# A change to a kernel

A Trainium2 kernel in raw Bass for eight cores. Each change is traced through the code before it is run; then its result is given, and at the end why.

## The inputs

From the reference program:

~~~python
kernel_name = 'mk_sandwich_d1_jaxref_r8_26dc1e'
~~~

The reference program's inputs, by name, type and shape, before any split over the cores:

~~~text
L0_attn_x: float32 [16, 512, 128]
L0_attn_Wq: float32 [128, 128]
L0_attn_Wk: float32 [128, 128]
L0_attn_Wv: float32 [128, 128]
L0_attn_lambda_params: float32 [4]
L0_attn_g1: float32 [128]
L0_attn_g2: float32 [8]
L0_attn_g3: float32 [128]
L0_attn_W1: float32 [128, 128]
L0_attn_W2: float32 [128, 128]
L0_ffn_w1_w: float32 [512, 128]
L0_ffn_w1_s: float32 [512]
L0_ffn_w2_w: float32 [512, 128]
L0_ffn_w2_s: float32 [512]
L0_ffn_h1_w: float32 [512, 512]
L0_ffn_h1_s: float32 [512]
L0_ffn_h2_w: float32 [512, 512]
L0_ffn_h2_s: float32 [512]
L0_ffn_w3_w: float32 [128, 512]
L0_ffn_w3_s: float32 [128]
~~~

## The kernel

This version passes the check below. Parts that the changes do not touch are left out, as marked.

~~~python
import concourse.bass as bass
from concourse import mybir
from contextlib import ExitStack
def layer_program(nc, x, wqk1, w23, rows, columns, f12_t, h1_t, h2_t, out):
    f32 = mybir.dt.float32
    f32r = mybir.dt.float32r
    ALU = mybir.AluOpType
    ACT = mybir.ActivationFunctionType
    X_AXIS = mybir.AxisListType.X
    TOKENS, E = x.shape
    PT = 128
    TILES = TOKENS // PT
    PAIR = 2
    PAIRS = TILES // PAIR
    PTOK = PAIR * PT
    H = 16
    HD = E // H
    HALF = HD // 2
    DH = h1_t.shape[1]
    NC = DH // PT
    QK = 2 * E
    KV = HD * HD
    KV_RING = 2
    MISC_BANKS = 2
    FFN_BANKS = 3
    W_RING = 4
    EPS = 2.0 ** -23
    LN_EPS = 1e-5
    LAMBDA_INIT = 0.2
    SCALE = (E // 2) ** -0.5
    EXP_AND_LN, GELU_AND_TANH = "natural_log_exp_and_others", "gelu_and_others"
# ... lines 32 to 34 left out
    with ctx:
        def sb(name, shape, dt=f32):
            return ctx.enter_context(nc.sbuf_tensor(name, shape, dt))
        def sem(name):
            return ctx.enter_context(nc.semaphore(name))
# ... lines 40 to 60 left out
        centre = sb("centre", [PT, PT])
        gained_centre = sb("gained_centre", [PT, PT])
        names = ("f12", "h1", "h2")
        w_cols = dict(f12=2 * DH, h1=NC * DH, h2=NC * DH)
        w_full = {n: sb(n + "_full", [PT, w_cols[n]]) for n in names}
        w_hi = {n: sb(n + "_hi", [PT, w_cols[n]], f32r) for n in names}
        w_dram = dict(f12=f12_t, h1=h1_t.rearrange("(k p) o -> p k o", p=PT),
                      h2=h2_t.rearrange("(k p) o -> p k o", p=PT))
        rest_sums = sb("rest_sums", [PT, len(names)])
        rest_sum = sb("rest_sum", [PT, 1])
        rest_total = sb("rest_total", [PT, 1])
        has_rests = sb("has_rests", [PT, 1], mybir.dt.int32)
        xs = sb("xs", [PT, TILES, E])
        norms = ("in", "attn", "mid", "ffn")
        in_parts = sb("in_parts", [PT, TILES, 6])
        in_stats = sb("in_stats", [PT, TILES, 2])
        ln_ss = {n: sb("squares_" + n, [PT, TILES]) for n in norms[1:]}
        ln_rstd = {n: sb("rstd_" + n, [PT, TILES]) for n in norms}
        ln_arg = {n: sb("arg_" + n, [PT, TILES]) for n in norms}
        minus_half = sb("minus_half", [PT, TILES])
        eps_col = sb("eps_col", [PT, 1])
        xn = sb("xn", [PT, TILES, E])
        exp_part = sb("exp_part", [PT, 2, PAIR, QK])
        qkv_sb = sb("qkv_sb", [PT, TILES, 3 * E])
        kv_sb = sb("kv_sb", [PT, TILES, KV])
        kv_prods = sb("kv_prods", [PT, KV_RING, KV * H])
        w_prods = sb("w_prods", [PT, W_RING, H * KV])
        attn_sq = sb("attn_sq", [PT, TILES, E])
        head_ss = sb("head_ss", [PT, TILES, H])
# ... lines 90 to 98 left out
        x1 = sb("x1", [PT, TILES, E])
        x_t = sb("x_t", [E, TOKENS])
        attn_3t = sb("attn_3t", [E, TOKENS])
        mlp_t = x_t
        xn2_hi = sb("xn2_hi", [E, TOKENS], f32r)
        xn2_lo = sb("xn2_lo", [E, TOKENS], f32r)
        layers = ("gate", "h1", "h2")
        act_full = {n: sb(n + "_act", [PT, 2, NC, PTOK]) for n in layers}
        act_hi = {n: sb(n + "_act_hi", [PT, 2, NC, PTOK], f32r) for n in layers[:2]}
        act_lo = {n: sb(n + "_act_lo", [PT, 2, NC, PTOK], f32r) for n in layers[:2]}
        qkv_ps = ctx.enter_context(nc.psum_tensor("qkv_ps", [PT, PAIR, 512], f32))
        attn_ps = ctx.enter_context(nc.psum_tensor("attn_ps", [PT, 512], f32))
        misc_ps = ctx.enter_context(nc.psum_tensor("misc_ps", [PT, MISC_BANKS, 512], f32))
        ffn_ps = ctx.enter_context(nc.psum_tensor("ffn_ps", [PT, FFN_BANKS, 512], f32))
        ffn_banks = [ffn_ps[:, b, :] for b in range(FFN_BANKS)] + [qkv_ps[:, b, :] for b in range(PAIR)]
        def each(name, n):
            return [sem(f"{name}_{i}") for i in range(n)]
        x_loaded = each("x_loaded", PAIRS)
        wqk1_loaded, w23_loaded = sem("wqk1_loaded"), sem("w23_loaded")
        rows_loaded, columns_loaded = sem("rows_loaded"), sem("columns_loaded")
        w_loaded = {n: sem(n + "_loaded") for n in names}
        out_stored = sem("out_stored")
        ident_step = sem("ident_step")
# ... lines 122 to 130 left out
        gained_centre_ready = sem("gained_centre_ready")
        projections_ps = sem("projections_ps")
        projections_ready = sem("projections_ready")
        w3_scaled = sem("w3_scaled")
        w23_sum_ready = sem("w23_sum_ready")
        w23_mean_ready = sem("w23_mean_ready")
        w23_ready = sem("w23_ready")
        w_hi_ready = {n: sem(n + "_hi_ready") for n in names}
        rest_sums_ready = sem("rest_sums_ready")
        rest_sum_ready = sem("rest_sum_ready")
        rest_total_ready = sem("rest_total_ready")
        flag_ready = sem("flag_ready")
        parts_ready = sem("parts_ready")
        stats_ready = {n: sem("stats_ready_" + n) for n in norms}
        arg_ready = {n: sem("arg_ready_" + n) for n in norms}
        small_ready = sem("small_ready")
        rstd_ready = {n: sem("rstd_ready_" + n) for n in norms}
        x_t_ps = sem("x_t_ps")
        x_t_ready = each("x_t_ready", PAIRS)
        qkv_ps_ready = sem("qkv_ps_ready")
# ... lines 151 to 158 left out
        attn_ready = sem("attn_ready")
        attn_sq_ready = sem("attn_sq_ready")
# ... lines 161 to 186 left out
        y_ps = sem("y_ps")
        out_ready = sem("out_ready")
        def tiles(p):
            return range(PAIR * p, PAIR * p + PAIR)
        def pair(p):
            return slice(PAIR * p, PAIR * p + PAIR)
        def columns_of(p):
            return slice(p * PTOK, (p + 1) * PTOK)
        def gate_uses(p):
            return [(what, p, j) for j in range(NC) for what in ("f1", "f2")]
        def hidden_uses(what, p):
            return [(what, p, j) for j in range(NC)]
        MISC_USES = [
            ("projections", 0), ("x_t", 0), ("x_t", 1), ("x_t", 2), ("x_t", 3), ("attn_3t", 0), ("mlp", 0),
            ("block", 0), ("attn_3t", 1), ("mlp", 1), ("block", 1), ("xn2_t", 0), ("attn_3t", 2), ("xn2_t", 1),
            ("mlp", 2), ("block", 2), ("attn_3t", 3), ("mlp", 3), ("xn2_t", 2), ("block", 3), ("xn2_t", 3), ("y", 0),
            ("y", 1), ("y", 2), ("y", 3), ("y_second", PAIRS - 1)]
        FFN_USES = [
            *gate_uses(0), ("f1", 1, 0), ("f2", 1, 0), ("f1", 1, 1), ("h1", 0, 0), ("f2", 1, 1), ("f1", 1, 2),
            ("f2", 1, 2), ("h1", 0, 1), ("h1", 0, 2), ("f1", 1, 3), ("h1", 0, 3), ("f2", 1, 3), ("h2", 0, 0),
            ("h1", 1, 0), ("f1", 2, 0), ("f2", 2, 0), ("f1", 2, 1), ("h2", 0, 1), ("f2", 2, 1), ("h1", 1, 1),
            ("f1", 2, 2), ("h1", 1, 2), ("f2", 2, 2), ("h1", 1, 3), ("f1", 2, 3), ("f2", 2, 3), ("h2", 0, 2),
            ("h2", 1, 0), ("h2", 0, 3), ("f1", 3, 0), ("h1", 2, 0), ("f2", 3, 0), ("f1", 3, 1), ("f2", 3, 1),
# ... lines 210 to 212 left out
            ("h2", 3, 3)]
        def misc_bank(what, p):
            return misc_ps[:, MISC_USES.index((what, p)) % MISC_BANKS, :]
        def y_bank(p, t):
            return misc_bank("y_second" if p == PAIRS - 1 and t % PAIR else "y", p)
        def ffn_bank(what, p, j):
            return ffn_banks[FFN_USES.index((what, p, j)) % len(ffn_banks)][:, :PTOK]
        def wait_misc_bank_read(pe, what, p):
            place = MISC_USES.index((what, p)) - MISC_BANKS
            if place >= 0:
                before, b = MISC_USES[place]
                if before in ("x_t", "attn_3t"):
                    pe.wait_ge(dict(x_t=x_t_ready, attn_3t=attn_3t_ready)[before][b], 1)
                else:
                    pe.wait_ge(dict(projections=projections_ready, mlp=mlp_ready, block=x1_ready, xn2_t=xn2_lo_ready,
                                    y=out_ready)[before], b + 1)
        def wait_ffn_bank_read(pe, what, p, j):
            place = FFN_USES.index((what, p, j)) - len(ffn_banks)
            if place >= 0:
                before, b, j_before = FFN_USES[place]
                reader = dict(f1=silu_ready, f2=full_ready["gate"], h1=full_ready["h1"], h2=full_ready["h2"])[before]
                pe.wait_ge(reader, NC * b + j_before + 1)
            elif place >= FFN_BANKS - len(ffn_banks):
                pe.wait_ge(qkv_ready, PAIRS)
        def take_projections(engine, copy):
            engine.wait_ge(projections_ps, 1)
            bank = misc_bank("projections", 0)
            copy(wqkv_centred[:, 0:QK], bank[:, 0:QK], (1.0 + EPS) ** -0.5)
            copy(wqkv_centred[:, QK:], bank[:, QK:3 * E], (1.0 + EPS) ** -0.5 * SCALE).then_inc(projections_ready, 1)
        def take_kv_products(engine, compute, t):
            p = t // PAIR
            engine.wait_ge(elu_ready, p + 1)
            if t >= KV_RING:
                engine.wait_ge(kv_ready, t - KV_RING + 1)
            k_ap = qkv_sb[:, t, E:QK].rearrange("p (e h) -> p e h", h=H)[:, None, :, :].broadcast_to([PT, HD, HD, H])
            v_ap = qkv_sb[:, t, QK:].rearrange("p (d h) -> p d h", h=H)[:, :, None, :].broadcast_to([PT, HD, HD, H])
            compute.tensor_tensor(kv_prods[:, t % KV_RING, :].rearrange("p (d e h) -> p d e h", d=HD, e=HD),
                                  k_ap, v_ap, ALU.mult).then_inc(kv_prods_ready[t], 1)
        def take_w_products(engine, compute, t):
            engine.wait_ge(kv_ready, t + 1)
            if t >= W_RING:
                engine.wait_ge(attn_ready, t - W_RING + 1)
            q_ap = qkv_sb[:, t, 0:E].rearrange("p (h e) -> p h e", e=HD)[:, :, None, :].broadcast_to([PT, H, HD, HD])
            kv_ap = kv_sb[:, t, :].rearrange("p (d e) -> p d e", d=HD)[:, None, :, :].broadcast_to([PT, H, HD, HD])
            compute.tensor_tensor(w_prods[:, t % W_RING, :].rearrange("p (h d e) -> p h d e", h=H, d=HD),
                                  q_ap, kv_ap, ALU.mult).then_inc(w_prods_ready[t], 1)
        def take_heads(engine, compute, p):
            engine.wait_ge(attn_gained, p + 1)
            engine.wait_ge(head_rstd_ready, p + 1)
            compute.tensor_tensor(attn_2[:, pair(p), :].rearrange("p t (h d) -> p t h d", d=HD),
                                  attn_u[:, pair(p), :].rearrange("p t (h d) -> p t h d", d=HD),
                                  head_rstd[:, pair(p), :, None].broadcast_to([PT, PAIR, H, HD]), ALU.mult
                                  ).then_inc(attn_2_ready[p], 1)
        def take_token_gains(engine, compute, p):
            engine.wait_ge(attn_2_ready[p], 1)
            engine.wait_ge(gains_ready, 2)
            compute.tensor_tensor(attn_2g[:, pair(p), :], attn_2[:, pair(p), :],
                                  token_gain[:, None, :].broadcast_to([PT, PAIR, E]), ALU.mult
                                  ).then_inc(attn_2g_ready[p], 1)
        def take_low(engine, compute, name, p, j):
            engine.wait_ge(hi_ready[name, p % 2][j], p // 2 + 1)
            compute.tensor_tensor(act_lo[name][:, p % 2, j, :], act_full[name][:, p % 2, j, :],
                                  act_hi[name][:, p % 2, j, :].bitcast(f32), ALU.subtract
                                  ).then_inc(lo_ready[name, p % 2][j], 1)
        def must_wait_sums(t, by_dve):
            return t > 0 and ((t - 1) in W_SUMS_ON_DVE) != by_dve
        attn_of_pair = attn_ps[:, 0:PTOK].rearrange("p (t e) -> p t e", e=E)
        def tile_of(bank, t):
            return bank[:, (t % PAIR) * E:(t % PAIR + 1) * E]
        W_SUMS_ON_DVE = (6, 7)
        W_SUMS_ON_PE = [t for t in range(TILES) if t not in W_SUMS_ON_DVE]
        block = ctx.enter_context(nc.Block())
        @block.sync
        def _(sp):
# ... lines 287 to 297 left out
            for p in range(PAIRS):
                sp.wait_ge(out_ready, p + 1)
                sp.dma_start(out_v[:, pair(p), :], x1[:, pair(p), :]).then_inc(out_stored, 16)
            sp.wait_ge(out_stored, 16 * PAIRS)
        @block.gpsimd
        def _(pool):
            def constants():
                nc.gpsimd.memset(ident[:, :], 0.0).then_inc(ident_step, 1)
                pool.wait_ge(ident_step, 1)
                nc.gpsimd.affine_select(out=ident[:, :], in_=ident[:, :], compare_op=ALU.not_equal, fill=1.0, base=0,
                                        pattern=[[-1, PT]], channel_multiplier=1).then_inc(ident_ready, 1)
                pool.wait_ge(ident_ready, 1)
                nc.gpsimd.tensor_scalar(centre[:, :], ident[:, :], -1.0 / E, None, ALU.add).then_inc(centre_ready, 1)
                nc.gpsimd.memset(minus_half[:, :], -0.5).then_inc(small_ready, 1)
                nc.gpsimd.memset(eps_col[:, :], EPS).then_inc(small_ready, 1)
                pool.wait_ge(small_ready, 2)
            def gains():
                pool.wait_ge(rows_loaded, 16)
                nc.gpsimd.tensor_scalar(head_gain[:, :].rearrange("p (h d) -> p h d", d=HD),
                                        g2_row[:, None, :].broadcast_to([PT, H, HD]),
                                        1.0 - LAMBDA_INIT, None, ALU.mult).then_inc(gains_ready, 1)
                nc.gpsimd.tensor_scalar(token_gain[:, :], g3_row, E ** 0.5, None, ALU.mult).then_inc(gains_ready, 1)
            def scales():
                pool.wait_ge(columns_loaded, 16)
                nc.gpsimd.tensor_scalar(half_f1_scale[:, :], f1_scale, 0.5, None, ALU.mult).then_inc(half_scale_ready, 1)
                pool.wait_ge(half_scale_ready, 1)
                nc.gpsimd.tensor_tensor(gate_scale[:, :], half_f1_scale[:, :], f2_scale, ALU.mult
                                        ).then_inc(scales_ready, 1)
            def rstd(name, p):
                pool.wait_ge(stats_ready[name], p + 1)
                eps = LN_EPS * EPS / (1.0 + EPS) if name == "in" else LN_EPS
                if name in ln_ss:
                    nc.gpsimd.tensor_scalar(ln_arg[name][:, pair(p)], ln_ss[name][:, pair(p)], 1.0 / E, eps,
                                            ALU.mult, ALU.add).then_inc(arg_ready[name], 1)
                else:
                    nc.gpsimd.tensor_scalar(ln_arg[name][:, pair(p)], in_stats[:, pair(p), 1], eps, None, ALU.add
                                            ).then_inc(arg_ready[name], 1)
                pool.wait_ge(arg_ready[name], p + 1)
                nc.gpsimd.tensor_tensor(ln_rstd[name][:, pair(p)], ln_arg[name][:, pair(p)], minus_half[:, pair(p)],
                                        ALU.pow).then_inc(rstd_ready[name], 1)
            def token_rstd(p):
                pool.wait_ge(tok_ss_ready, p + 1)
                nc.gpsimd.tensor_scalar(tok_arg[:, pair(p)], tok_ss[:, pair(p)], E * EPS, None, ALU.add
                                        ).then_inc(tok_arg_ready, 1)
                pool.wait_ge(tok_arg_ready, p + 1)
                nc.gpsimd.tensor_tensor(tok_rstd[:, pair(p)], tok_arg[:, pair(p)], minus_half[:, pair(p)], ALU.pow
                                        ).then_inc(tok_rstd_ready, 1)
            def lambda_identity():
                pool.wait_ge(lambda_ready, 1)
                nc.gpsimd.tensor_scalar(lam_ident[:, :], ident[:, :], minus_lambda, None, ALU.mult
                                        ).then_inc(lam_ident_ready, 1)
            def scale_w3():
                pool.wait_ge(w23_loaded, 16)
                nc.gpsimd.tensor_tensor(w23_sb[:, 1:, :], w23_sb[:, 1:, :],
                                        f3_scale_row[:, None, :].broadcast_to([PT, NC, E]), ALU.mult
                                        ).then_inc(w3_scaled, 1)
            def centre_w23():
                pool.wait_ge(w23_sum_ready, 1)
                nc.gpsimd.tensor_scalar(w23_mean[:, :], w23_sum[:, :], 1.0 / E, None, ALU.mult).then_inc(w23_mean_ready, 1)
                pool.wait_ge(w23_mean_ready, 1)
                nc.gpsimd.tensor_tensor(w23_centred[:, :, :], w23_sb[:, :, :],
                                        w23_mean[:, :, None].broadcast_to([PT, 1 + NC, E]), ALU.subtract
                                        ).then_inc(w23_ready, 1)
            def flag():
                pool.wait_ge(rest_sums_ready, len(names))
                nc.gpsimd.tensor_tensor(rest_sum[:, :], rest_sums[:, 0:1], rest_sums[:, 1:2], ALU.add
                                        ).then_inc(rest_sum_ready, 1)
                pool.wait_ge(rest_sum_ready, 1)
                nc.gpsimd.tensor_tensor(rest_sum[:, :], rest_sum[:, :], rest_sums[:, 2:3], ALU.add
                                        ).then_inc(rest_sum_ready, 1)
                pool.wait_ge(rest_sum_ready, 2)
                nc.gpsimd.partition_all_reduce(rest_total[:, :], rest_sum[:, :], PT, bass.bass_isa.ReduceOp.add
                                               ).then_inc(rest_total_ready, 1)
                pool.wait_ge(rest_total_ready, 1)
                nc.gpsimd.tensor_scalar(has_rests[:, :], rest_total[:, :], 0.0, None, ALU.is_gt).then_inc(flag_ready, 1)
            def kv_products(t):
                take_kv_products(pool, nc.gpsimd, t)
            def w_products(t):
                take_w_products(pool, nc.gpsimd, t)
            def heads(p):
                take_heads(pool, nc.gpsimd, p)
            def token_gains(p):
                take_token_gains(pool, nc.gpsimd, p)
            def low(name, p, j):
                take_low(pool, nc.gpsimd, name, p, j)
            constants(); gains(); rstd("in", 0); scale_w3(); rstd("in", 1); lambda_identity(); centre_w23()
            rstd("in", 2); scales(); kv_products(1); w_products(0); kv_products(3); rstd("in", 3); w_products(2)
            kv_products(5); flag(); token_gains(0); token_rstd(0); kv_products(6); w_products(5); token_gains(1)
            token_rstd(1); rstd("attn", 0); w_products(7); rstd("mid", 0); rstd("attn", 1); token_rstd(2)
            rstd("mid", 1); token_gains(3); token_rstd(3); low("gate", 0, 0); low("gate", 0, 1); low("gate", 0, 2)
            rstd("attn", 2); low("gate", 1, 0); rstd("mid", 2); low("h1", 0, 1); low("h1", 0, 2); low("gate", 1, 3)
            rstd("attn", 3); low("gate", 2, 0); rstd("mid", 3); low("h1", 1, 1); low("h1", 1, 2); low("gate", 2, 2)
            low("h1", 1, 3); low("gate", 2, 3); low("gate", 3, 0); rstd("ffn", 0); low("h1", 2, 1); low("h1", 2, 2)
            low("gate", 3, 1); rstd("ffn", 1); low("h1", 3, 0); low("h1", 3, 1); low("h1", 3, 2); low("h1", 3, 3)
            rstd("ffn", 2); rstd("ffn", 3)
        @block.scalar
        def _(act):
            def lambda_exp():
                act.wait_ge(lam_step, 1)
                nc.scalar.activation(lam_work[:, 2:4], lam_work[:, 0:2], ACT.Exp).then_inc(lam_exp, 1)
            def weights_high(k):
                n = names[k]
                act.wait_ge(w_loaded[n], 16)
                nc.scalar.activation(w_hi[n][:, :], w_full[n][:, :], ACT.Copy).then_inc(w_hi_ready[n], 1)
            def rests(k):
                n = names[k]
                low_halves = w_full[n][:, :].bitcast(mybir.dt.uint16)[:, 0::2]
                act.wait_ge(w_loaded[n], 16)
                if k > 0:
                    act.wait_ge(rest_sums_ready, k)
                nc.scalar.activation(act_full["h2"][:, :, :, :].rearrange("p i c s -> p (i c s)")[:, 0:w_cols[n]],
                                     low_halves, ACT.Copy, accum_out=rest_sums[:, k:k + 1]).then_inc(rest_sums_ready, 1)
            def copy_projections():
                take_projections(act, lambda to, ps, factor: nc.scalar.activation(to, ps, ACT.Copy, scale=factor))
            def copy_x_t(p):
                act.wait_ge(x_t_ps, p + 1)
                nc.scalar.activation(x_t[:, columns_of(p)], misc_bank("x_t", p)[:, 0:PTOK], ACT.Copy
                                     ).then_inc(x_t_ready[p], 1)
# ... lines 416 to 431 left out
            def squares(p):
                act.wait_ge(attn_ready, PAIR * p + PAIR)
                nc.scalar.activation(attn_sq[:, pair(p), :], attn_of_pair, ACT.Square).then_inc(attn_sq_ready, 1)
            def load_table(functions):
                nc.scalar.preload_act_table_set(functions)
            def head_rstd_of(p):
                if p == 0:
                    act.wait_ge(small_ready, 2)
                act.wait_ge(head_ss_ready, p + 1)
                nc.scalar.activation(head_ln[:, pair(p), :], head_ss[:, pair(p), :], ACT.Ln, bias=eps_col[:, 0:1],
                                     scale=1.0 / HD).then_inc(head_ln_ready, 1)
                act.wait_ge(head_ln_ready, p + 1)
                nc.scalar.activation(head_rstd[:, pair(p), :], head_ln[:, pair(p), :], ACT.Exp, scale=-0.5
                                     ).then_inc(head_rstd_ready, 1)
            def token_squares(p):
                act.wait_ge(attn_2_ready[p], 1)
                for t in tiles(p):
                    last = nc.scalar.activation(attn_u[:, t, :], attn_2[:, t, :], ACT.Square, accum_out=tok_ss[:, t:t + 1])
                last.then_inc(tok_ss_ready, 1)
            def copy_attn_3t(p):
                act.wait_ge(attn_3t_ps, p + 1)
                nc.scalar.activation(attn_3t[:, columns_of(p)], misc_bank("attn_3t", p)[:, 0:PTOK], ACT.Copy
                                     ).then_inc(attn_3t_ready[p], 1)
            def mlp_gelu(p):
                act.wait_ge(mlp_ps, p + 1)
                nc.scalar.activation(mlp_t[:, columns_of(p)], misc_bank("mlp", p)[:, 0:PTOK], ACT.Gelu
                                     ).then_inc(mlp_ready, 1)
            def xn2_high(p):
                act.wait_ge(xn2_t_ps, p + 1)
                nc.scalar.activation(xn2_hi[:, columns_of(p)], misc_bank("xn2_t", p)[:, 0:PTOK], ACT.Copy
                                     ).then_inc(xn2_hi_ready[p], 1)
            def block_squares(p):
                act.wait_ge(block_ps, p + 1)
                for t in tiles(p):
                    last = nc.scalar.activation(attn_sq[:, t, :], tile_of(misc_bank("block", p), t), ACT.Square,
                                                accum_out=ln_ss["attn"][:, t:t + 1])
                last.then_inc(stats_ready["attn"], 1)
# ... lines 469 to 488 left out
            def high(name, p, j):
                act.wait_ge(full_ready[name], NC * p + j + 1)
                nc.scalar.activation(act_hi[name][:, p % 2, j, :], act_full[name][:, p % 2, j, :], ACT.Copy
                                     ).then_inc(hi_ready[name, p % 2][j], 1)
# ... lines 493 to 522 left out
        def _(dve):
            def gain_centre():
                dve.wait_ge(centre_ready, 1)
                dve.wait_ge(columns_loaded, 16)
                nc.vector.tensor_scalar(gained_centre[:, :], centre[:, :], g1_col, None, ALU.mult
                                        ).then_inc(gained_centre_ready, 1)
            def copy_projections():
                take_projections(dve, lambda to, ps, factor: nc.vector.tensor_scalar(to, ps, factor, None, ALU.mult))
            def lambda_products():
                dve.wait_ge(rows_loaded, 16)
                nc.vector.tensor_tensor(lam_work[:, 0:2], lam_sb[:, 0:4:2], lam_sb[:, 1:4:2], ALU.mult
                                        ).then_inc(lam_step, 1)
# ... lines 535 to 541 left out
            def weights_high(k):
                n = names[k]
                dve.wait_ge(w_loaded[n], 16)
                nc.vector.tensor_copy(w_hi[n][:, :], w_full[n][:, :]).then_inc(w_hi_ready[n], 1)
            def copy_x_t(p):
                dve.wait_ge(x_t_ps, p + 1)
                nc.vector.tensor_copy(x_t[:, columns_of(p)], misc_bank("x_t", p)[:, 0:PTOK]).then_inc(x_t_ready[p], 1)
            def xn2_high(p):
                dve.wait_ge(xn2_t_ps, p + 1)
                nc.vector.tensor_copy(xn2_hi[:, columns_of(p)], misc_bank("xn2_t", p)[:, 0:PTOK]
                                      ).then_inc(xn2_hi_ready[p], 1)
            def copy_attn_3t(p):
                dve.wait_ge(attn_3t_ps, p + 1)
                nc.vector.tensor_copy(attn_3t[:, columns_of(p)], misc_bank("attn_3t", p)[:, 0:PTOK]
                                      ).then_inc(attn_3t_ready[p], 1)
            def w23_sum_of():
                dve.wait_ge(w3_scaled, 1)
                nc.vector.tensor_reduce(w23_sum[:, :], w23_sb[:, :, :], X_AXIS, ALU.add).then_inc(w23_sum_ready, 1)
            def statistics_in(p):
                dve.wait_ge(x_loaded[p], 16)
                for t in tiles(p):
                    last = nc.vector.bn_stats(in_parts[:, t, :], xs[:, t, :])
                last.then_inc(parts_ready, 1)
                dve.wait_ge(parts_ready, p + 1)
                for t in tiles(p):
                    last = nc.vector.bn_aggr(in_stats[:, t, :], in_parts[:, t, :])
                last.then_inc(stats_ready["in"], 1)
            def elu(p):
                dve.wait_ge(exp_ready, p + 1)
                qk = qkv_sb[:, pair(p), 0:QK]
                nc.vector.scalar_tensor_tensor(qk, exp_part[:, p % 2, :, :], -1.0, qk, ALU.add, ALU.max
                                               ).then_inc(elu_ready, 1)
            def kv_products(t):
                take_kv_products(dve, nc.vector, t)
            def kv_sums(t):
                dve.wait_ge(kv_prods_ready[t], 1)
                sums = nc.vector.tensor_reduce(kv_sb[:, t, :], kv_prods[:, t % KV_RING, :].rearrange("p (g h) -> p g h", h=H),
                                               X_AXIS, ALU.add)
                if t not in W_SUMS_ON_DVE:
                    sums.then_inc(kv_ready, 1)
                else:
                    sums.then_inc(kv_summed, 1)
                    dve.wait_ge(kv_summed, W_SUMS_ON_DVE.index(t) + 1)
                    dve.wait_ge(lambda_ready, 1)
                    half = kv_sb[:, t, :].rearrange("p (d e) -> p d e", e=HD)[:, :, HALF:]
                    nc.vector.tensor_scalar(half, half, minus_lambda, None, ALU.mult).then_inc(kv_ready, 1)
            def w_products(t):
                take_w_products(dve, nc.vector, t)
            def w_sums(t):
                if must_wait_sums(t, True):
                    dve.wait_ge(attn_ready, t)
                if t >= PAIR and t % PAIR == 0:
                    dve.wait_ge(attn_gained, t // PAIR)
                dve.wait_ge(w_prods_ready[t], 1)
                nc.vector.tensor_reduce(tile_of(attn_ps, t), w_prods[:, t % W_RING, :].rearrange("p (g e) -> p g e", e=HD),
                                        X_AXIS, ALU.add).then_inc(attn_ready, 1)
            def head_sums(p):
                dve.wait_ge(attn_sq_ready, p + 1)
                nc.vector.tensor_reduce(head_ss[:, pair(p), :],
                                        attn_sq[:, pair(p), :].rearrange("p t (h d) -> p t h d", d=HD), X_AXIS, ALU.add
                                        ).then_inc(head_ss_ready, 1)
            def gain_heads(p):
                if p == 0:
                    dve.wait_ge(gains_ready, 2)
                dve.wait_ge(attn_sq_ready, p + 1)
                nc.vector.tensor_tensor(attn_u[:, pair(p), :], attn_of_pair,
                                        head_gain[:, None, :].broadcast_to([PT, PAIR, E]), ALU.mult
                                        ).then_inc(attn_gained, 1)
            def heads(p):
                take_heads(dve, nc.vector, p)
            def token_gains(p):
                take_token_gains(dve, nc.vector, p)
            def tokens(p):
                dve.wait_ge(tok_rstd_ready, p + 1)
                dve.wait_ge(attn_2g_ready[p], 1)
                for t in tiles(p):
                    last = nc.vector.scalar_tensor_tensor(attn_3[:, t, :], attn_2g[:, t, :], tok_rstd[:, t:t + 1],
                                                          attn_2[:, t, :], ALU.mult, ALU.add)
                last.then_inc(attn_3_ready, 1)
            def block_residual(p):
                dve.wait_ge(rstd_ready["attn"], p + 1)
                bank = misc_bank("block", p)
                for t in tiles(p):
                    last = nc.vector.scalar_tensor_tensor(x1[:, t, :], tile_of(bank, t),
                                                          ln_rstd["attn"][:, t:t + 1], xs[:, t, :], ALU.mult, ALU.add)
                last.then_inc(x1_ready, 1)
            def normalise_mid(p):
                dve.wait_ge(rstd_ready["mid"], p + 1)
                for t in tiles(p):
                    last = nc.vector.tensor_scalar(xn[:, t, :], x1[:, t, :], in_stats[:, t, 0:1],
                                                   ln_rstd["mid"][:, t:t + 1], ALU.subtract, ALU.mult)
                last.then_inc(xn2_ready, 1)
            def xn2_low(p):
                dve.wait_ge(xn2_hi_ready[p], 1)
                nc.vector.tensor_tensor(xn2_lo[:, columns_of(p)], misc_bank("xn2_t", p)[:, 0:PTOK],
                                        xn2_hi[:, columns_of(p)].bitcast(f32), ALU.subtract).then_inc(xn2_lo_ready, 1)
            def silu(p, j):
                dve.wait_ge(tanh_ready, NC * p + j + 1)
                chunk = act_full["gate"][:, p % 2, j, :]
                nc.vector.scalar_tensor_tensor(chunk, chunk, 1.0, ffn_bank("f1", p, j), ALU.add, ALU.mult
                                               ).then_inc(silu_ready, 1)
# ... lines 643 to 648 left out
            def high(name, p, j):
                dve.wait_ge(full_ready[name], NC * p + j + 1)
                nc.vector.tensor_copy(act_hi[name][:, p % 2, j, :], act_full[name][:, p % 2, j, :]
                                      ).then_inc(hi_ready[name, p % 2][j], 1)
            def low(name, p, j):
                take_low(dve, nc.vector, name, p, j)
            def final(p):
                dve.wait_ge(rstd_ready["ffn"], p + 1)
                for t in tiles(p):
                    last = nc.vector.scalar_tensor_tensor(x1[:, t, :], tile_of(y_bank(p, t), t),
                                                          ln_rstd["ffn"][:, t:t + 1], x1[:, t, :], ALU.mult, ALU.add)
                last.then_inc(out_ready, 1)
            gain_centre(); statistics_in(0); lambda_products(); statistics_in(1); lambda_sum(); copy_x_t(0)
            copy_x_t(1); w23_sum_of(); statistics_in(2); weights_high(0); statistics_in(3); copy_x_t(3); elu(0)
            kv_products(0); kv_sums(0); kv_sums(1); elu(1); w_products(1); kv_products(2); kv_sums(2); elu(2)
            kv_sums(3); kv_products(4); head_sums(0); gain_heads(0); w_products(3); heads(0); kv_sums(4); elu(3)
            kv_sums(5); tokens(0); head_sums(1); gain_heads(1); w_products(4); kv_sums(6); heads(1); w_products(6)
            kv_products(7); tokens(1); kv_sums(7); block_residual(0); gain_heads(2); head_sums(2); w_sums(6)
            w_sums(7); normalise_mid(0); heads(2); head_sums(3); xn2_high(0); block_residual(1); xn2_low(0)
            gain_heads(3); token_gains(2); heads(3); tokens(2); normalise_mid(1); copy_attn_3t(2); silu(0, 0)
            gate(0, 0); silu(0, 1); xn2_low(1); silu(0, 2); gate(0, 1); gate(0, 2); silu(0, 3); high("gate", 0, 2)
            gate(0, 3); tokens(3); silu(1, 0); low("gate", 0, 3); gate(1, 0); silu(1, 1); block_residual(2)
            silu(1, 2); gate(1, 1); gate(1, 2); high("gate", 1, 1); high("h1", 0, 0); low("gate", 1, 1)
            low("gate", 1, 2); normalise_mid(2); low("h1", 0, 0); high("h1", 0, 2); silu(1, 3); gate(1, 3); xn2_low(2)
            low("h1", 0, 3); silu(2, 0); gate(2, 0); block_residual(3); high("gate", 2, 0); silu(2, 1)
            low("h1", 1, 0); gate(2, 1); high("gate", 2, 1); low("gate", 2, 1); normalise_mid(3); silu(2, 2)
# ... lines 675 to 678 left out
            high("h1", 3, 2); high("h1", 3, 3); final(2); final(3)
        @block.tensor
        def _(pe):
            pe.wait_ge(ident_ready, 1)
            def keep_clock(times):
                for _ in range(times):
                    nc.tensor.matmul(ffn_ps[:, FFN_BANKS - 1, 0:PT], ident[:, :], ident[:, :], start=True, stop=True)
            def transposes(bank, source, p):
                for t in tiles(p):
                    last = nc.tensor.transpose(bank[:, (t % PAIR) * PT:(t % PAIR + 1) * PT], source[:, t, :], ident[:, :])
                return last
            def centre_projections():
                wait_misc_bank_read(pe, "projections", 0)
                pe.wait_ge(wqk1_loaded, 16)
                pe.wait_ge(gained_centre_ready, 1)
                nc.tensor.matmul(misc_bank("projections", 0)[:, 0:3 * E], gained_centre[:, :], wqkv, start=True, stop=True
                                 ).then_inc(projections_ps, 1)
            def transpose_x(p):
                wait_misc_bank_read(pe, "x_t", p)
                pe.wait_ge(x_loaded[p], 16)
                transposes(misc_bank("x_t", p), xs, p).then_inc(x_t_ps, 1)
            def qkv(p):
                if p == 0:
                    pe.wait_ge(projections_ready, 1)
                else:
                    pe.wait_ge(qkv_ready, p)
                pe.wait_ge(x_t_ready[p], 1)
                for t in tiles(p):
                    last = nc.tensor.matmul(qkv_ps[:, t % PAIR, 0:3 * E], x_t[:, t * PT:(t + 1) * PT], wqkv_centred[:, :],
                                            start=True, stop=True)
                last.then_inc(qkv_ps_ready, 1)
            def w_sums(t):
                if t == W_SUMS_ON_PE[0]:
                    pe.wait_ge(lam_ident_ready, 1)
                if must_wait_sums(t, False):
                    pe.wait_ge(attn_ready, t)
                if t >= PAIR and t % PAIR == 0:
                    pe.wait_ge(attn_gained, t // PAIR)
                pe.wait_ge(w_prods_ready[t], 1)
                parts = w_prods[:, t % W_RING, :].rearrange("p (g e) -> p e g", e=HD)
                for e in range(HD):
                    last = nc.tensor.matmul(tile_of(attn_ps, t), (ident if e < HALF else lam_ident)[:, :], parts[:, e, :],
                                            start=(e == 0), stop=(e == HD - 1))
                last.then_inc(attn_ready, 1)
            def transpose_attn_3(p):
                wait_misc_bank_read(pe, "attn_3t", p)
                pe.wait_ge(attn_3_ready, p + 1)
                transposes(misc_bank("attn_3t", p), attn_3, p).then_inc(attn_3t_ps, 1)
            def mlp_up(p):
                wait_misc_bank_read(pe, "mlp", p)
                pe.wait_ge(attn_3t_ready[p], 1)
                nc.tensor.matmul(misc_bank("mlp", p)[:, 0:PTOK], w1, attn_3t[:, columns_of(p)], start=True, stop=True
                                 ).then_inc(mlp_ps, 1)
            def mlp_down(p):
                wait_misc_bank_read(pe, "block", p)
                if p == 0:
                    pe.wait_ge(centre_ready, 1)
                    pe.wait_ge(w23_ready, 1)
                pe.wait_ge(mlp_ready, p + 1)
                for t in tiles(p):
                    to = tile_of(misc_bank("block", p), t)
                    token = slice(t * PT, (t + 1) * PT)
                    nc.tensor.matmul(to, attn_3t[:, token], centre[:, :], start=True, stop=False)
                    last = nc.tensor.matmul(to, mlp_t[:, token], w23_centred[:, 0, :], start=False, stop=True)
                last.then_inc(block_ps, 1)
            def transpose_xn2(p):
                wait_misc_bank_read(pe, "xn2_t", p)
                pe.wait_ge(xn2_ready, p + 1)
                transposes(misc_bank("xn2_t", p), xn, p).then_inc(xn2_t_ps, 1)
            def up_chunk(what, p, j, exact):
                wait_ffn_bank_read(pe, what, p, j)
# ... lines 750 to 761 left out
            def gate_chunks(p, exact):
                for j in range(NC):
                    up_chunk("f1", p, j, exact)
                    up_chunk("f2", p, j, exact)
# ... lines 766 to 786 left out
            def hidden_start(what, p, exact):
                hidden_parts(what, p, 0, range(NC // 2), exact)
            def hidden_chunk(what, p, j, exact):
                hidden_parts(what, p, j, range(NC // 2 if j == 0 else 0, NC), exact)
            def hidden_chunks(what, p, exact):
                for j in range(NC):
                    hidden_chunk(what, p, j, exact)
            def down_parts(p, t, sources):
                to, token = tile_of(y_bank(p, t), t), slice((t % PAIR) * PT, (t % PAIR + 1) * PT)
                for k in sources:
                    pe.wait_ge(full_ready["h2"], NC * p + k + 1)
                    last = nc.tensor.matmul(to, act_full["h2"][:, p % 2, k, token], w23_centred[:, 1 + k, :],
                                            start=(k == 0), stop=(k == NC - 1))
                return last
            def tiles_started(p):
                return tiles(p) if p == PAIRS - 1 else tiles(p)[:1]
# ... lines 803 to 805 left out
                    wait_misc_bank_read(pe, "y_second", p)
                for t in tiles_started(p):
                    down_parts(p, t, range(NC - 1))
            def down(p):
                for t in tiles(p):
                    last = down_parts(p, t, range(NC - 1 if t in tiles_started(p) else 0, NC))
                last.then_inc(y_ps, 1)
            keep_clock(5); centre_projections(); transpose_x(0); keep_clock(1); transpose_x(1); qkv(0); transpose_x(2)
            transpose_x(3); keep_clock(2); qkv(1); keep_clock(4); qkv(2); keep_clock(10); qkv(3); w_sums(0); w_sums(1)
            keep_clock(9); w_sums(2); w_sums(3); keep_clock(4); transpose_attn_3(0); keep_clock(4); mlp_up(0)
            w_sums(4); mlp_down(0); w_sums(5); keep_clock(1); transpose_attn_3(1); keep_clock(1); mlp_up(1)
            keep_clock(1); mlp_down(1); keep_clock(7); transpose_xn2(0)
            def with_ffn(exact):
                keep_clock(6); up_chunk("f1", 0, 0, exact); keep_clock(2); up_chunk("f2", 0, 0, exact)
                transpose_attn_3(2); up_chunk("f1", 0, 1, exact); up_chunk("f2", 0, 1, exact); transpose_xn2(1)
                up_chunk("f1", 0, 2, exact); mlp_up(2); up_chunk("f2", 0, 2, exact); up_chunk("f1", 0, 3, exact)
                up_chunk("f2", 0, 3, exact); mlp_down(2); up_chunk("f1", 1, 0, exact); up_chunk("f2", 1, 0, exact)
                up_chunk("f1", 1, 1, exact); hidden_start("h1", 0, exact); up_chunk("f2", 1, 1, exact)
                transpose_attn_3(3); up_chunk("f1", 1, 2, exact); hidden_chunk("h1", 0, 0, exact)
                up_chunk("f2", 1, 2, exact); hidden_chunk("h1", 0, 1, exact); mlp_up(3)
                hidden_chunk("h1", 0, 2, exact); up_chunk("f1", 1, 3, exact); hidden_chunk("h1", 0, 3, exact)
                up_chunk("f2", 1, 3, exact); transpose_xn2(2); hidden_start("h2", 0, exact); mlp_down(3)
                hidden_start("h1", 1, exact); up_chunk("f1", 2, 0, exact); hidden_chunk("h2", 0, 0, exact)
                up_chunk("f2", 2, 0, exact); hidden_chunk("h1", 1, 0, exact); up_chunk("f1", 2, 1, exact)
                hidden_chunk("h2", 0, 1, exact); up_chunk("f2", 2, 1, exact); hidden_chunk("h1", 1, 1, exact)
                up_chunk("f1", 2, 2, exact); hidden_chunk("h1", 1, 2, exact); up_chunk("f2", 2, 2, exact)
                hidden_chunk("h1", 1, 3, exact); up_chunk("f1", 2, 3, exact); transpose_xn2(3)
                up_chunk("f2", 2, 3, exact); hidden_chunk("h2", 0, 2, exact); hidden_start("h2", 1, exact)
                hidden_chunk("h2", 0, 3, exact); up_chunk("f1", 3, 0, exact); hidden_start("h1", 2, exact)
                up_chunk("f2", 3, 0, exact); hidden_chunk("h2", 1, 0, exact); hidden_chunk("h1", 2, 0, exact)
                down_start(0); up_chunk("f1", 3, 1, exact); down(0); up_chunk("f2", 3, 1, exact)
                hidden_chunk("h1", 2, 1, exact); up_chunk("f1", 3, 2, exact); hidden_chunk("h1", 2, 2, exact)
                up_chunk("f2", 3, 2, exact); hidden_chunk("h1", 2, 3, exact); hidden_chunk("h2", 1, 1, exact)
                up_chunk("f1", 3, 3, exact); hidden_chunk("h2", 1, 2, exact); up_chunk("f2", 3, 3, exact)
                hidden_chunk("h2", 1, 3, exact); down_start(1); hidden_start("h1", 3, exact); down(1)
                hidden_chunk("h1", 3, 0, exact); hidden_start("h2", 2, exact); hidden_chunk("h1", 3, 1, exact)
                hidden_chunk("h2", 2, 0, exact); hidden_chunk("h1", 3, 2, exact); hidden_chunk("h2", 2, 1, exact)
                hidden_chunk("h1", 3, 3, exact); hidden_chunk("h2", 2, 2, exact); hidden_start("h2", 3, exact)
                hidden_chunk("h2", 2, 3, exact); down_start(2); hidden_chunk("h2", 3, 0, exact); down(2)
                hidden_chunk("h2", 3, 1, exact); hidden_chunk("h2", 3, 2, exact); hidden_chunk("h2", 3, 3, exact)
                down_start(3); down(3)
            pe.wait_ge(flag_ready, 1)
            rests = pe.value_load(has_rests[0:1, 0:1], min_val=0, max_val=1)
            with pe.If(rests == 0):
# ... lines 850 to 852 left out
def kernel(**inputs):
# ... lines 854 to 857 left out
    cores, heads, dim = 8, 16, 8
    a = {k.removeprefix("L0_"): np.asarray(v) for k, v in inputs.items()}
    def by_component(w):
        return w.reshape(heads, dim, -1).transpose(1, 0, 2).reshape(heads * dim, -1)
# ... lines 862 to 875 left out
    args = [nc.dram_tensor(name, v.shape, mb.dt.from_np(v.dtype), kind="ExternalInput").ap()
            for name, v in feeds[0].items()]
    args.append(nc.dram_tensor("out", shares.shape[1:], mb.dt.from_np(np.dtype("float32")), kind="ExternalOutput").ap())
# ... lines 879 to 882 left out
~~~

## The check

Each version is built for the chip and then run in the instruction-level simulator with its race detector on. The run must end, and the outputs must be finite and agree with the reference within bounds. A version can fail by a data race, a semaphore race, a deadlock, NaN or inf, wrong values, a read of memory that it has not written, or a refusal by the build. The simulator fills memory that was never written with NaN and refuses most reads of bytes that still belong to an earlier tile.

## Change 1, to the kernel above

~~~diff
--- before.py
+++ after.py
@@ -67,9 +67,8 @@
         w_dram = dict(f12=f12_t, h1=h1_t.rearrange("(k p) o -> p k o", p=PT),
                       h2=h2_t.rearrange("(k p) o -> p k o", p=PT))
         rest_sums = sb("rest_sums", [PT, len(names)])
-        rest_sum = sb("rest_sum", [PT, 1])
-        rest_total = sb("rest_total", [PT, 1])
-        has_rests = sb("has_rests", [PT, 1], mybir.dt.int32)
+        ones_col = sb("ones_col", [PT, 1])
+        has_rests = sb("has_rests", [1, 1], mybir.dt.int32)
         xs = sb("xs", [PT, TILES, E])
         norms = ("in", "attn", "mid", "ffn")
         in_parts = sb("in_parts", [PT, TILES, 6])
@@ -137,8 +136,7 @@
         w23_ready = sem("w23_ready")
         w_hi_ready = {n: sem(n + "_hi_ready") for n in names}
         rest_sums_ready = sem("rest_sums_ready")
-        rest_sum_ready = sem("rest_sum_ready")
-        rest_total_ready = sem("rest_total_ready")
+        rest_total_ps = sem("rest_total_ps")
         flag_ready = sem("flag_ready")
         parts_ready = sem("parts_ready")
         stats_ready = {n: sem("stats_ready_" + n) for n in norms}
@@ -197,7 +195,7 @@
         def hidden_uses(what, p):
             return [(what, p, j) for j in range(NC)]
         MISC_USES = [
-            ("projections", 0), ("x_t", 0), ("x_t", 1), ("x_t", 2), ("x_t", 3), ("attn_3t", 0), ("mlp", 0),
+            ("projections", 0), ("x_t", 0), ("x_t", 1), ("x_t", 2), ("x_t", 3), ("rests", 0), ("attn_3t", 0), ("mlp", 0),
             ("block", 0), ("attn_3t", 1), ("mlp", 1), ("block", 1), ("xn2_t", 0), ("attn_3t", 2), ("xn2_t", 1),
             ("mlp", 2), ("block", 2), ("attn_3t", 3), ("mlp", 3), ("xn2_t", 2), ("block", 3), ("xn2_t", 3), ("y", 0),
             ("y", 1), ("y", 2), ("y", 3), ("y_second", PAIRS - 1)]
@@ -225,7 +223,7 @@
                     pe.wait_ge(dict(x_t=x_t_ready, attn_3t=attn_3t_ready)[before][b], 1)
                 else:
                     pe.wait_ge(dict(projections=projections_ready, mlp=mlp_ready, block=x1_ready, xn2_t=xn2_lo_ready,
-                                    y=out_ready)[before], b + 1)
+                                    y=out_ready, rests=flag_ready)[before], b + 1)
         def wait_ffn_bank_read(pe, what, p, j):
             place = FFN_USES.index((what, p, j)) - len(ffn_banks)
             if place >= 0:
@@ -252,9 +250,9 @@
             engine.wait_ge(kv_ready, t + 1)
             if t >= W_RING:
                 engine.wait_ge(attn_ready, t - W_RING + 1)
-            q_ap = qkv_sb[:, t, 0:E].rearrange("p (h e) -> p h e", e=HD)[:, :, None, :].broadcast_to([PT, H, HD, HD])
-            kv_ap = kv_sb[:, t, :].rearrange("p (d e) -> p d e", d=HD)[:, None, :, :].broadcast_to([PT, H, HD, HD])
-            compute.tensor_tensor(w_prods[:, t % W_RING, :].rearrange("p (h d e) -> p h d e", h=H, d=HD),
+            q_ap = qkv_sb[:, t, 0:E].rearrange("p (h e) -> p e h", e=HD)[:, :, :, None].broadcast_to([PT, HD, H, HD])
+            kv_ap = kv_sb[:, t, :].rearrange("p (d e) -> p e d", d=HD)[:, :, None, :].broadcast_to([PT, HD, H, HD])
+            compute.tensor_tensor(w_prods[:, t % W_RING, :].rearrange("p (e h d) -> p e h d", e=HD, h=H),
                                   q_ap, kv_ap, ALU.mult).then_inc(w_prods_ready[t], 1)
         def take_heads(engine, compute, p):
             engine.wait_ge(attn_gained, p + 1)
@@ -310,7 +308,8 @@
                 nc.gpsimd.tensor_scalar(centre[:, :], ident[:, :], -1.0 / E, None, ALU.add).then_inc(centre_ready, 1)
                 nc.gpsimd.memset(minus_half[:, :], -0.5).then_inc(small_ready, 1)
                 nc.gpsimd.memset(eps_col[:, :], EPS).then_inc(small_ready, 1)
-                pool.wait_ge(small_ready, 2)
+                nc.gpsimd.memset(ones_col[:, :], 1.0).then_inc(small_ready, 1)
+                pool.wait_ge(small_ready, 3)
             def gains():
                 pool.wait_ge(rows_loaded, 16)
                 nc.gpsimd.tensor_scalar(head_gain[:, :].rearrange("p (h d) -> p h d", d=HD),
@@ -358,18 +357,6 @@
                 nc.gpsimd.tensor_tensor(w23_centred[:, :, :], w23_sb[:, :, :],
                                         w23_mean[:, :, None].broadcast_to([PT, 1 + NC, E]), ALU.subtract
                                         ).then_inc(w23_ready, 1)
-            def flag():
-                pool.wait_ge(rest_sums_ready, len(names))
-                nc.gpsimd.tensor_tensor(rest_sum[:, :], rest_sums[:, 0:1], rest_sums[:, 1:2], ALU.add
-                                        ).then_inc(rest_sum_ready, 1)
-                pool.wait_ge(rest_sum_ready, 1)
-                nc.gpsimd.tensor_tensor(rest_sum[:, :], rest_sum[:, :], rest_sums[:, 2:3], ALU.add
-                                        ).then_inc(rest_sum_ready, 1)
-                pool.wait_ge(rest_sum_ready, 2)
-                nc.gpsimd.partition_all_reduce(rest_total[:, :], rest_sum[:, :], PT, bass.bass_isa.ReduceOp.add
-                                               ).then_inc(rest_total_ready, 1)
-                pool.wait_ge(rest_total_ready, 1)
-                nc.gpsimd.tensor_scalar(has_rests[:, :], rest_total[:, :], 0.0, None, ALU.is_gt).then_inc(flag_ready, 1)
             def kv_products(t):
                 take_kv_products(pool, nc.gpsimd, t)
             def w_products(t):
@@ -382,7 +369,7 @@
                 take_low(pool, nc.gpsimd, name, p, j)
             constants(); gains(); rstd("in", 0); scale_w3(); rstd("in", 1); lambda_identity(); centre_w23()
             rstd("in", 2); scales(); kv_products(1); w_products(0); kv_products(3); rstd("in", 3); w_products(2)
-            kv_products(5); flag(); token_gains(0); token_rstd(0); kv_products(6); w_products(5); token_gains(1)
+            kv_products(5); token_gains(0); token_rstd(0); kv_products(6); w_products(5); token_gains(1)
             token_rstd(1); rstd("attn", 0); w_products(7); rstd("mid", 0); rstd("attn", 1); token_rstd(2)
             rstd("mid", 1); token_gains(3); token_rstd(3); low("gate", 0, 0); low("gate", 0, 1); low("gate", 0, 2)
             rstd("attn", 2); low("gate", 1, 0); rstd("mid", 2); low("h1", 0, 1); low("h1", 0, 2); low("gate", 1, 3)
@@ -587,13 +574,16 @@
                     nc.vector.tensor_scalar(half, half, minus_lambda, None, ALU.mult).then_inc(kv_ready, 1)
             def w_products(t):
                 take_w_products(dve, nc.vector, t)
+            def flag():
+                dve.wait_ge(rest_total_ps, 1)
+                nc.vector.tensor_scalar(has_rests[:, :], misc_bank("rests", 0)[0:1, 0:1], 0.0, None, ALU.is_gt).then_inc(flag_ready, 1)
             def w_sums(t):
                 if must_wait_sums(t, True):
                     dve.wait_ge(attn_ready, t)
                 if t >= PAIR and t % PAIR == 0:
                     dve.wait_ge(attn_gained, t // PAIR)
                 dve.wait_ge(w_prods_ready[t], 1)
-                nc.vector.tensor_reduce(tile_of(attn_ps, t), w_prods[:, t % W_RING, :].rearrange("p (g e) -> p g e", e=HD),
+                nc.vector.tensor_reduce(tile_of(attn_ps, t), w_prods[:, t % W_RING, :].rearrange("p (e g) -> p g e", e=HD),
                                         X_AXIS, ALU.add).then_inc(attn_ready, 1)
             def head_sums(p):
                 dve.wait_ge(attn_sq_ready, p + 1)
@@ -662,7 +652,7 @@
             copy_x_t(1); w23_sum_of(); statistics_in(2); weights_high(0); statistics_in(3); copy_x_t(3); elu(0)
             kv_products(0); kv_sums(0); kv_sums(1); elu(1); w_products(1); kv_products(2); kv_sums(2); elu(2)
             kv_sums(3); kv_products(4); head_sums(0); gain_heads(0); w_products(3); heads(0); kv_sums(4); elu(3)
-            kv_sums(5); tokens(0); head_sums(1); gain_heads(1); w_products(4); kv_sums(6); heads(1); w_products(6)
+            kv_sums(5); flag(); tokens(0); head_sums(1); gain_heads(1); w_products(4); kv_sums(6); heads(1); w_products(6)
             kv_products(7); tokens(1); kv_sums(7); block_residual(0); gain_heads(2); head_sums(2); w_sums(6)
             w_sums(7); normalise_mid(0); heads(2); head_sums(3); xn2_high(0); block_residual(1); xn2_low(0)
             gain_heads(3); token_gains(2); heads(3); tokens(2); normalise_mid(1); copy_attn_3t(2); silu(0, 0)
@@ -715,11 +705,19 @@
                 if t >= PAIR and t % PAIR == 0:
                     pe.wait_ge(attn_gained, t // PAIR)
                 pe.wait_ge(w_prods_ready[t], 1)
-                parts = w_prods[:, t % W_RING, :].rearrange("p (g e) -> p e g", e=HD)
+                parts = w_prods[:, t % W_RING, :].rearrange("p (e g) -> p e g", e=HD)
                 for e in range(HD):
                     last = nc.tensor.matmul(tile_of(attn_ps, t), (ident if e < HALF else lam_ident)[:, :], parts[:, e, :],
                                             start=(e == 0), stop=(e == HD - 1))
                 last.then_inc(attn_ready, 1)
+            def total_rests():
+                wait_misc_bank_read(pe, "rests", 0)
+                pe.wait_ge(small_ready, 3)
+                for k in range(len(names)):
+                    pe.wait_ge(rest_sums_ready, k + 1)
+                    last = nc.tensor.matmul(misc_bank("rests", 0)[0:1, 0:1], ones_col[:, :], rest_sums[:, k:k + 1], start=(k == 0),
+                                            stop=(k == len(names) - 1))
+                last.then_inc(rest_total_ps, 1)
             def transpose_attn_3(p):
                 wait_misc_bank_read(pe, "attn_3t", p)
                 pe.wait_ge(attn_3_ready, p + 1)
@@ -812,7 +810,7 @@
                 last.then_inc(y_ps, 1)
             keep_clock(5); centre_projections(); transpose_x(0); keep_clock(1); transpose_x(1); qkv(0); transpose_x(2)
             transpose_x(3); keep_clock(2); qkv(1); keep_clock(4); qkv(2); keep_clock(10); qkv(3); w_sums(0); w_sums(1)
-            keep_clock(9); w_sums(2); w_sums(3); keep_clock(4); transpose_attn_3(0); keep_clock(4); mlp_up(0)
+            total_rests(); keep_clock(9); w_sums(2); w_sums(3); keep_clock(4); transpose_attn_3(0); keep_clock(4); mlp_up(0)
             w_sums(4); mlp_down(0); w_sums(5); keep_clock(1); transpose_attn_3(1); keep_clock(1); mlp_up(1)
             keep_clock(1); mlp_down(1); keep_clock(7); transpose_xn2(0)
             def with_ffn(exact):
~~~

### Trace

1. The hunks in order.
 - SBUF: `rest_sum`, `rest_total` go; `ones_col` [128,1] arrives; `has_rests` becomes [1,1] int32.
 - Semaphores: `rest_sum_ready`, `rest_total_ready` go; `rest_total_ps` arrives.
 - `MISC_USES` gains `("rests", 0)` at index 5.
 - `wait_misc_bank_read` maps `rests` to `flag_ready`.
 - `take_w_products` stores `w_prods` as (e h d), formerly (h d e).
 - `constants()` adds a third `small_ready` increment and waits for 3.
 - Pool's `flag()` and its call go; DVE gets `flag()` between `kv_sums(5)` and `tokens(0)`.
 - DVE and PE `w_sums` read the new layout.
 - PE gets `total_rests()` after `w_sums(1)`.

2. Allocation. SBUF loses two [128,1] fp32 tensors and gains one, so there is no growth. `has_rests` is read only as `has_rests[0:1, 0:1]` by `value_load`, inside [1,1]. The removed names appear in printed code only in the removed lines. `rest_sums` is still written by ACT's `rests(k)`.

3. Misc bank rotation. The new indices are: projections 0, x_t 1 to 4, rests 5, attn_3t(0) 6, mlp(0) 7, block(0) 8, attn_3t(1) 9, and so on to y(0) 22, y(3) 25, y_second 26. Rests lies in bank 1. Its predecessor is index 3, `("x_t", 2)`, so PE waits for `x_t_ready[2]` ≥ 1. attn_3t(0) in bank 0 now waits for index 4, `x_t_ready[3]`. mlp(0) in bank 1 waits for index 5: `flag_ready` ≥ 0+1, which DVE's `flag()` gives once. From block(0) on, each use keeps its old predecessor; only parity flips. Middle: xn2_t(1) is 14, predecessor xn2_t(0) at 12, wait `xn2_lo_ready` ≥ 1. Last: y_second 26, predecessor y(2) at 24, wait `out_ready` ≥ 3; y(3) is 25, predecessor y(1), wait 2. y(3) and y_second still occupy different banks. Printed readers obtain banks through `misc_bank`, so the flip reaches them too.

4. Does PE issue in list order? `transpose_x(3)`, then `total_rests()`, then `transpose_attn_3(0)`, then `mlp_up(0)`: indices 4, 5, 6, 7. It matches.

5. The new matmuls. The stationary operand is `ones_col` [128,1], the moving one `rest_sums[:, k:k+1]` [128,1], both fp32 in SBUF; the output is fp32 [1,1] at partition 0 of bank 1. K=128, M=1, N=1: shapes agree, and the output sits inside one bank. `start=(k == 0)` clears the bits over the bank's first quadrant, and k=1, 2 add. By the Trainium skill's PSUM page, another first-matmul in the same bank and quadrant would break the group. `keep_clock` writes `ffn_ps`, a different tensor, and comes afterwards. Could a live partial sum or unread data lie in bank 1? The last occupant, x_t(2), has been copied out under the wait of step 3.

6. Who writes the operands first? `ones_col` is written by Pool's memset, the third `small_ready` increment; PE waits for 3. `rest_sums[:, k]` is written by ACT with the accumulator output, its increment on that instruction; ACT waits `rest_sums_ready` ≥ k before column k, and PE waits for k+1. Three increments, three thresholds, one writer. While PE reads column 0, ACT may write column 1: disjoint bytes.

7. Is ACT's remaining `act.wait_ge(small_ready, 2)` now ambiguous? Three Pool memsets increment: `minus_half`, `eps_col`, `ones_col`. ACT needs `eps_col`, the second. The Trainium skill's GPSIMD page says consecutive Pool instructions are no barrier between cores, yet completion requires all eight cores, and each core reaches N+1 only after its share of N. Hence the third cannot complete before the second, and value 2 means the first two. The users of `minus_half` are on Pool behind the wait for 3. No other engine increments this semaphore.

8. DVE `flag()`: input PSUM [1,1] fp32, a single tensor input, output int32 in SBUF, `is_gt` 0.0 gives 0 or 1. DVE may read PSUM. It waits `rest_total_ps` ≥ 1, attached to the third matmul; matmuls complete in order. The next PE write to bank 1, mlp(0), waits for `flag_ready`. No other engine reads that bank then. The low halves are unsigned, so no sums cancel, and positive stays positive. PE's `value_load` follows `pe.wait_ge(flag_ready, 1)`.

9. The w_prods layout. `q_ap[p,e,h,d] = q[h,e]`: rearranged to p e h, then a new last axis broadcast to HD=8. `kv_ap[p,e,h,d] = kv[d,e]`: p e d with a new axis at h, broadcast to 16. The output splits 1024 as e=8, h=16, d=8. Element (e,h,d) sits at 128e + 8h + d. PE's `parts[:, e, :]` of (e g) covers 128e to 128e+127, g = 8h+d, which is the column order of `tile_of(attn_ps, t)`. First e=0 reads 0..127; e=4 reads 512..639 with `lam_ident`; e=7 reads 896..1023. The DVE reduction views the same block as p g e, step 128 over e, summing e. For t=6, 7, `kv_sb` has e ≥ HALF scaled by `minus_lambda` beforehand, and its (d e) layout is unchanged. Both producers share one function, so Pool's and DVE's tiles have one layout. Every operand has the partition dim plus three free dims.

10. Removed Pool block: did a later access rely on its wait? Pool's next calls, `token_gains(0)` and `token_rstd(0)`, carry waits on `attn_2_ready[0]`, `gains_ready`, `tok_ss_ready`. The scratch written by `rests` in `act_full["h2"]` is finished before `flag_ready` through ACT → PE → DVE, so PE's FFN section still comes after it.

11. Is there a cycle? DVE `flag()` needs PE through `w_sums(1)`, which needs Pool `w_products(0)`, DVE `w_products(1)` and the qkv stages: all earlier on DVE. ACT must also deliver three `rests` without first needing attn_ready ≥ 4 (from `squares(1)`), since `w_sums(2)` and `w_sums(3)` follow `total_rests()`. ACT's call order is in the left-out lines 493 to 522. The old order constrains it: Pool's `flag()` preceded `token_gains(0)`, on which `tokens(0)` and hence `copy_attn_3t(0)` depend, so the third `rests` already precedes that copy. Likewise `head_rstd_of(1)` needs `head_sums(1)`, behind `tokens(0)`. `squares(0)`, `head_rstd_of(0)` and `token_squares(0)` need only work before DVE's `flag()` and PE's `total_rests()`. Only a `squares(1)` ahead of the third `rests` would close a cycle; the printed lines do not show one.

12. Weighing. Layout, bank rotation, operand legality and semaphore thresholds all close. The riskiest new access is the fp32 rests group in misc bank 1, closed by `x_t_ready[2]` before it and `rests=flag_ready` after it. The residual doubt is ACT's unseen order in step 11. The forecast is a pass.

Verdict before the run: it passes the check (chance of passing: 87 in 100).

### Result

The version passed the check. It also gave the right result on a Trainium2 chip.

## Why change 1 passed

A near version failed with a data race:

~~~text
PsumBankConflict: PSUM bank conflict (core 0): Activation READ(attn_ps) and the earlier PE WRITE(attn_ps) both use PSUM bank 2, partitions 0-31, and nothing orders them: the earlier instruction is PE instruction #58 and engine Activation is only synchronized with PE instructions through #55.
Prior Instruction I-975 :  PE Matmult wait:S[rest_sums_ready]>=3 out=[dt.float32@attn_ps_set+511:[[512, 1], [1, 1]]] in=[dt.float32@rest_sums_set+2:[[3, 128], [1, 1]], dt.float32@ones_col_set:[[1, 128], [1, 1]]] start_tensor_calc=False stop_tensor_calc=True tile_size=(128, 32) tile_position=(0, 0)  update:S[rest_total_ps]++1
[cut]
~~~

From that version to this one:

~~~diff
--- before.py
+++ after.py
@@ -109,5 +109,4 @@
         attn_ps = ctx.enter_context(nc.psum_tensor("attn_ps", [PT, 512], f32))
         misc_ps = ctx.enter_context(nc.psum_tensor("misc_ps", [PT, MISC_BANKS, 512], f32))
-        rest_total = attn_ps[0:1, 2 * PTOK - 1:2 * PTOK]
         ffn_ps = ctx.enter_context(nc.psum_tensor("ffn_ps", [PT, FFN_BANKS, 512], f32))
         ffn_banks = [ffn_ps[:, b, :] for b in range(FFN_BANKS)] + [qkv_ps[:, b, :] for b in range(PAIR)]
@@ -197,5 +196,5 @@
             return [(what, p, j) for j in range(NC)]
         MISC_USES = [
-            ("projections", 0), ("x_t", 0), ("x_t", 1), ("x_t", 2), ("x_t", 3), ("attn_3t", 0), ("mlp", 0),
+            ("projections", 0), ("x_t", 0), ("x_t", 1), ("x_t", 2), ("x_t", 3), ("rests", 0), ("attn_3t", 0), ("mlp", 0),
             ("block", 0), ("attn_3t", 1), ("mlp", 1), ("block", 1), ("xn2_t", 0), ("attn_3t", 2), ("xn2_t", 1),
             ("mlp", 2), ("block", 2), ("attn_3t", 3), ("mlp", 3), ("xn2_t", 2), ("block", 3), ("xn2_t", 3), ("y", 0),
@@ -225,5 +224,5 @@
                 else:
                     pe.wait_ge(dict(projections=projections_ready, mlp=mlp_ready, block=x1_ready, xn2_t=xn2_lo_ready,
-                                    y=out_ready)[before], b + 1)
+                                    y=out_ready, rests=flag_ready)[before], b + 1)
         def wait_ffn_bank_read(pe, what, p, j):
             place = FFN_USES.index((what, p, j)) - len(ffn_banks)
@@ -578,5 +577,5 @@
             def flag():
                 dve.wait_ge(rest_total_ps, 1)
-                nc.vector.tensor_scalar(has_rests[:, :], rest_total, 0.0, None, ALU.is_gt).then_inc(flag_ready, 1)
+                nc.vector.tensor_scalar(has_rests[:, :], misc_bank("rests", 0)[0:1, 0:1], 0.0, None, ALU.is_gt).then_inc(flag_ready, 1)
             def w_sums(t):
                 if must_wait_sums(t, True):
@@ -713,8 +712,9 @@
                 last.then_inc(attn_ready, 1)
             def total_rests():
+                wait_misc_bank_read(pe, "rests", 0)
                 pe.wait_ge(small_ready, 3)
                 for k in range(len(names)):
                     pe.wait_ge(rest_sums_ready, k + 1)
-                    last = nc.tensor.matmul(rest_total, ones_col[:, :], rest_sums[:, k:k + 1], start=(k == 0),
+                    last = nc.tensor.matmul(misc_bank("rests", 0)[0:1, 0:1], ones_col[:, :], rest_sums[:, k:k + 1], start=(k == 0),
                                             stop=(k == len(names) - 1))
                 last.then_inc(rest_total_ps, 1)
~~~

The place most easily broken is where the [1,1] rests total lives in PSUM. In this version it has its own turn in the misc rotation: `("rests", 0)` at index 5, bank 1. `wait_misc_bank_read(pe, "rests", 0)` holds PE until `x_t_ready[2]` reaches 1, and `rests=flag_ready` holds `mlp(0)`, the bank's next use, until DVE's `flag()` has read the total.

The near version put it at `attn_ps[0:1, 2 * PTOK - 1:2 * PTOK]`, column 511 of the attention bank, without either wait. The message names that matmul (I-975, output `attn_ps_set+511`) and an Activation read of `attn_ps`, both in PSUM bank 2, partitions 0-31. ACT was synchronized with PE only through #55, while the matmul is #58. The reader is likely `squares(0)`: it waits for `attn_ready` ≥ 2, which the last matmul of `w_sums(1)` gives on completion, so that count says nothing of the three later matmuls of `total_rests()`.

Disjoint columns do not help. By the Trainium skill's page "PSUM — Partial Sum Buffer", two engines on one bank and quadrant at once collide whatever the columns. The lines that differ move the total to a bank whose previous reader and next writer are both ordered against it.

The trace in hindsight. The forecast was right. Steps 3, 5 and 8 decided it: the total's bank, its predecessor's wait and its reader's wait, recounted as index 5, bank 1, predecessor index 3, successor index 7. Step 5 asked about live data in the bank, which is the near version's fault. Step 11 rested partly on ACT's left-out call order; the pass settles its doubt about a cycle through `squares(1)`. Step 7's reading of `small_ready` at 2 of 3 drew no report from the race detector, and the chip run gave the right result. The layout change of step 9 is confirmed by the values.

To carry over. When a small matmul result is given a place in PSUM, check by bank and quadrant, not by column, that every other engine's access to that bank is ordered against both the write and the read of the result.
